# A change to a kernel

A Trainium2 kernel in Tile. Each change is traced through the code before it is run; then its result is given, and at the end why.

## The kernel

This version passes the check below.

~~~python
from contextlib import ExitStack
import concourse.bass as bass
import concourse.tile as tile
from concourse import mybir
from concourse._compat import with_exitstack
from concourse.masks import make_identity, make_upper_triangular
F32 = mybir.dt.float32
AF = mybir.ActivationFunctionType
ALU = mybir.AluOpType
AX = mybir.AxisListType
P = 128
EPS = 1e-5
@with_exitstack
def tile_linear_attention_block(
    ctx: ExitStack,
    tc: tile.TileContext,
    x: bass.AP,
    ln_g: bass.AP,
    ln_b: bass.AP,
    w_qkv: bass.AP,
    b_qkv: bass.AP,
    w_gate: bass.AP,
    b_gate: bass.AP,
    w_proj: bass.AP,
    b_proj: bass.AP,
    u1: bass.AP,
    v1: bass.AP,
    b1: bass.AP,
    u2: bass.AP,
    v2: bass.AP,
    b2: bass.AP,
    out: bass.AP,
):
    nc = tc.nc
    B, T, D = x.shape
    DH = 32
    H = D // DH
    NK = D // P
    HG = P // DH
    FF = v1.shape[1]
    NF = FF // P
    R = u1.shape[1]
    NJ = 4
    BT = NJ * P
    NC = B * T // P
    NBLK = NC // NJ
    SEQ = T // P
    assert D == 512 and R == P and T % BT == 0
    xf = x.flatten_outer_dims()
    of = out.flatten_outer_dims()
    const = ctx.enter_context(tc.tile_pool(name="const", bufs=1))
    xp = ctx.enter_context(tc.tile_pool(name="xp", bufs=16))
    work = ctx.enter_context(tc.tile_pool(name="work", bufs=1))
    psum = ctx.enter_context(tc.tile_pool(name="psum", bufs=1, space=bass.MemoryType.PSUM))
    def bank(name):
        return psum.tile([P, 512], F32, tag="bank", bufs=6, name=name)
    x_of = {}
    def load_x(c):
        t = xp.tile([P, D], F32, tag="x", name=f"x_{c}")
        nc.sync.dma_start(t, xf[bass.ts(c, P), :])
        x_of[c] = t
    def columns(src, n, name):
        t = const.tile([P, n], F32, tag=name, name=name)
        nc.scalar.dma_start(t, src.rearrange("(k p) -> p k", p=P))
        return t
    def weights(src, name, cols=1):
        k, n = src.shape[0] // P, src.shape[1]
        t = const.tile([P, k, n], F32, tag=name, name=name)
        step = max(1, k // 4)
        pieces = []
        for m in range(cols):
            at = slice(m * n // cols, (m + 1) * n // cols)
            for c in range(0, k, step):
                pieces.append(
                    lambda c=c, at=at: nc.sync.dma_start(
                        t[:, c : c + step, at],
                        src[c * P : (c + step) * P, at].rearrange("(k p) n -> p k n", p=P),
                    )
                )
        return t, pieces
    def load(pieces):
        for piece in pieces:
            piece()
    load_x(0)
    g_col = columns(ln_g, NK, "g_col")
    b_col = columns(ln_b, NK, "b_col")
    def row(src, tag, bufs, name):
        t = work.tile([1, D], F32, tag=tag, bufs=bufs, name=name)
        nc.scalar.dma_start(t, src.unsqueeze(0))
        return t
    bg_one = row(b_gate, "a", 4, "bg_one")
    bqkv_one = [row(b_qkv[bass.ts(n, D)], "a", 4, f"bqkv_one_{n}") for n in range(3)]
    bp_one = row(b_proj, "oT", 1, "bp_one")
    b2_one = row(b2, "pT", 1, "b2_one")
    b1_col = columns(b1, NF, "b1_col")
    wg, pieces = weights(w_gate, "wg")
    load(pieces)
    for c in range(1, NJ):
        load_x(c)
    wqkv, pieces = weights(w_qkv, "wqkv", cols=3)
    load(pieces)
    load_x(NJ)
    wp, pieces = weights(w_proj, "wp")
    load(pieces)
    for c in range(NJ + 1, NJ + 2):
        load_x(c)
    u1_sb, pieces = weights(u1, "u1_sb")
    load(pieces)
    v1_sb, pieces = weights(v1, "v1_sb")
    load(pieces)
    u2_sb, pieces = weights(u2, "u2_sb")
    load(pieces)
    v2_sb, pieces = weights(v2, "v2_sb")
    load(pieces)
    ident = const.tile([P, P], F32, tag="ident", name="ident")
    make_identity(nc, ident)
    causal = const.tile([P, P], F32, tag="causal", name="causal")
    make_upper_triangular(nc, causal, val=1.0, diag=True)
    own_head = const.tile([P, P], F32, tag="own_head", name="own_head")
    nc.gpsimd.memset(own_head, 0.0)
    for r in range(HG):
        nc.gpsimd.memset(own_head[r * DH : (r + 1) * DH, r * DH : (r + 1) * DH], 1.0)
    keep = const.tile([P, NK, P + 1], F32, tag="keep", name="keep")
    nc.gpsimd.memset(keep, 1.0)
    nc.gpsimd.memset(keep[:, :, 0:1], 0.0)
    eps_col = const.tile([P, 1], F32, tag="eps_col", name="eps_col")
    nc.gpsimd.memset(eps_col, EPS)
    def new_moments(name):
        return work.tile([P, NJ, nc.vector.BN_AGGR_DIM], F32, tag="mv", bufs=5, name=name)
    def moments(src, mv, j):
        st = work.tile([P, nc.vector.BN_STATS_DIM], F32, tag="st", bufs=4, name="st")
        nc.vector.bn_stats(st, src)
        nc.vector.bn_aggr(mv[:, j, :], st)
    def inverse_deviation(var, tag, name):
        n = var.shape[-1]
        sd = work.tile([P, NJ], F32, tag="sd", bufs=4, name=f"sd_{name}")
        nc.scalar.activation(sd[:, 0:n], var, AF.Sqrt, bias=eps_col)
        rs = work.tile([P, NJ], F32, tag=tag, bufs=5, name=f"{tag}_{name}")
        nc.vector.reciprocal(rs[:, 0:n], sd[:, 0:n])
        return rs[:, 0:n]
    def normalizer(mean, rs, name):
        n = rs.shape[-1]
        shift = work.tile([P, NJ], F32, tag="shift", bufs=6, name=f"shift_{name}")
        nc.vector.scalar_tensor_tensor(shift[:, 0:n], mean, -1.0, rs, ALU.mult, ALU.mult)
        return rs, shift
    def normalized(src, norm, j, name):
        t = work.tile([P, D], F32, tag="xn", bufs=6, name=name)
        rs, shift = norm
        nc.scalar.activation(
            t, src, AF.Identity, scale=rs[:, j : j + 1], bias=shift[:, j : j + 1]
        )
        return t
    def features_first(src, name):
        ps = bank(name)
        for k in range(NK):
            nc.tensor.transpose(ps[:, bass.ts(k, P)], src[:, bass.ts(k, P)], ident)
        return ps.rearrange("p (g t) -> p g t", t=P)
    first_norm = {}
    def first_norm_factors(chunks, mv):
        at = slice(chunks[0] % NJ, chunks[-1] % NJ + 1)
        name = str(chunks[0])
        rs = inverse_deviation(mv[:, at, 1], "rs_o", name)
        norm = normalizer(mv[:, at, 0], rs, f"o{name}")
        inner = work.tile([P, NJ], F32, tag="inner", bufs=2, name=f"inner_{name}")
        inner = inner[:, 0 : len(chunks)]
        nc.vector.tensor_tensor(inner, mv[:, at, 1], rs, ALU.mult)
        nc.vector.tensor_tensor(inner, inner, rs, ALU.mult)
        scale = inverse_deviation(inner, "scale", name)
        for n, c in enumerate(chunks):
            first_norm[c] = norm, n, scale[:, n : n + 1]
    xlT_of = {}
    def normalize_chunk(c):
        norm, n, _ = first_norm[c]
        xl = normalized(x_of[c], norm, n, f"xl_{c}")
        t = work.tile([P, NK, P], F32, tag="xlT", bufs=NJ, name=f"xlT_{c}")
        def transposes():
            nc.scalar.copy(t, features_first(xl, f"ps_xl_{c}"))
            xlT_of[c] = t
        return transposes
    def project(c, w, col, name):
        ps = bank(name)
        for k in range(NK):
            nc.tensor.matmul(
                ps,
                xlT_of[c][:, k, :],
                w[:, k, col : col + D],
                start=(k == 0),
                stop=(k == NK - 1),
            )
        return ps
    def temp(name):
        return work.tile([P, D], F32, tag="tmp", bufs=2, name=name)
    def gate_of(c):
        ps = project(c, wg, 0, f"ps_g_{c}")
        gate = work.tile([P, D], F32, tag="gate", bufs=NJ, name=f"gate_{c}")
        nc.vector.tensor_add(gate, ps, bg_row)
        total = work.tile([P, 1], F32, tag="total", bufs=NJ, name=f"total_{c}")
        nc.scalar.activation(gate, gate, AF.Sigmoid, accum_out=total)
        rg = work.tile([P, 1], F32, tag="rg", bufs=NJ, name=f"rg_{c}")
        return gate, total, rg
    def gate_factor(total, rg):
        nc.vector.tensor_scalar(rg, total, 1.0 / D, EPS, ALU.mult, ALU.add)
        nc.vector.reciprocal(rg, rg)
    def squares_of(c, n, gate, rg):
        ps = project(c, wqkv, n * D, f"ps_qk_{c}_{n}")
        t = temp(f"qk_{c}_{n}")
        nc.vector.scalar_tensor_tensor(
            t, ps, first_norm[c][2], bqkv_row[:, n * D : (n + 1) * D], ALU.mult, ALU.add
        )
        nc.vector.scalar_tensor_tensor(t, t, 0.0, gate, ALU.max, ALU.mult)
        sq = work.tile([P, D], F32, tag="qk"[n], bufs=2, name=f"{'qk'[n]}_{c}")
        nc.scalar.activation(sq, t, AF.Square, scale=rg)
        return sq
    def values_of(c):
        scale = first_norm[c][2]
        ps = project(c, wqkv, 2 * D, f"ps_v_{c}")
        v = work.tile([P, D], F32, tag="v", bufs=2, name=f"v_{c}")
        nc.vector.scalar_tensor_tensor(
            v, ps, scale, bqkv_row[:, 2 * D : 3 * D], ALU.mult, ALU.add
        )
        return v
    state = {"S": None, "sums": None, "bank": None}
    def transposed(c, q, k):
        qT = work.tile([P, NK, P], F32, tag="qT", bufs=2, name=f"qT_{c}")
        kT = work.tile([P, NK, P + 1], F32, tag="kT", bufs=2, name=f"kT_{c}")
        if c % SEQ == 0:
            nc.gpsimd.memset(kT[:, :, 0:1], 0.0)
        else:
            nc.gpsimd.tensor_copy(kT[:, :, 0:1], state["sums"][:, :, P : P + 1])
        nc.scalar.activation(
            kT[:, :, 1 : P + 1], features_first(k, f"ps_kT_{c}"), AF.Identity, bias=eps_col
        )
        nc.scalar.activation(qT, features_first(q, f"ps_qT_{c}"), AF.Identity, bias=eps_col)
        nc.gpsimd.tensor_scalar_add(k, k, EPS)
        sums = work.tile([P, NK, P + 1], F32, tag="sums", bufs=2, name=f"sums_{c}")
        flat = "p g t -> p (g t)"
        nc.vector.tensor_tensor_scan(
            sums.rearrange(flat),
            keep.rearrange(flat),
            kT.rearrange(flat),
            0.0,
            ALU.mult,
            ALU.add,
        )
        state["sums"] = sums
        qs = work.tile([P, NK, P], F32, tag="qsum", name=f"qsum_{c}")
        nc.gpsimd.tensor_mul(qs, qT, sums[:, :, 1 : P + 1])
        return qT, kT, qs
    def scores_of(c, qT, kT):
        ps = [bank(f"ps_a_{c}_{r}") for r in range(HG)]
        for g in range(NK):
            for r in range(HG):
                rows = slice(r * DH, (r + 1) * DH)
                nc.tensor.matmul(
                    ps[r][:, bass.ts(g, P)],
                    kT[rows, g, 1 : P + 1],
                    qT[rows, g, :],
                    start=True,
                    stop=True,
                )
        scores = []
        for r in range(HG):
            a = work.tile([P, NK, P], F32, tag="a", bufs=4, name=f"a_{c}_{r}")
            nc.vector.tensor_tensor(
                a,
                ps[r].rearrange("p (g t) -> p g t", t=P),
                causal.unsqueeze(1).to_broadcast([P, NK, P]),
                ALU.mult,
            )
            scores.append(a)
        return scores
    def inverse_denominators(c, qs):
        back = work.tile([P, H, DH], F32, tag="back", name=f"back_{c}")
        nc.vector.transpose(back.rearrange("p n d -> p (n d)"), qs.rearrange("p g t -> p (g t)"))
        den = work.tile([P, H], F32, tag="den", bufs=2, name=f"den_{c}")
        nc.vector.reduce_sum(den, back, axis=AX.X)
        nc.vector.tensor_scalar_add(den, den, EPS)
        nc.vector.reciprocal(den, den)
        inv = work.tile([P, NK, P], F32, tag="inv", bufs=2, name=f"inv_{c}")
        nc.vector.transpose(
            inv.rearrange("p g t -> p (g t)"), den.unsqueeze(2).to_broadcast([P, H, DH])
        )
        return inv
    def weighted(c, scores, qT, k, v, inv):
        S = state["S"]
        first = c % SEQ == 0
        num = bank(f"ps_n_{c}")
        if not first:
            for g in range(NK):
                nc.tensor.matmul(
                    num[:, bass.ts(g, P)],
                    S[:, g, :],
                    qT[:, g, :],
                    start=(g == 0),
                    stop=False,
                    skip_group_check=True,
                )
        for g in range(NK):
            for r in range(HG):
                h = g * HG + r
                nc.tensor.matmul(
                    num[r * DH : (r + 1) * DH, bass.ts(g, P)],
                    v[:, h * DH : (h + 1) * DH],
                    scores[r][:, g, :],
                    start=first and g == 0,
                    stop=True,
                    skip_group_check=True,
                )
        oT = work.tile([P, NK, P], F32, tag="oT", name=f"oT_{c}")
        nc.vector.tensor_tensor(oT, num.rearrange("p (g t) -> p g t", t=P), inv, ALU.mult)
        if c % SEQ != SEQ - 1:
            if first:
                state["bank"] = psum.tile([P, 512], F32, tag="S", name=f"ps_S_{c}")
            for g in range(NK):
                nc.tensor.matmul(
                    state["bank"][:, bass.ts(g, P)],
                    k[:, bass.ts(g, P)],
                    v[:, bass.ts(g, P)],
                    start=first and g == 0,
                    stop=True,
                    skip_group_check=True,
                )
            new = work.tile([P, NK, P], F32, tag="S", bufs=2, name=f"S_{c}")
            nc.vector.tensor_tensor(
                new,
                state["bank"].rearrange("p (g e) -> p g e", e=P),
                own_head.unsqueeze(1).to_broadcast([P, NK, P]),
                ALU.mult,
            )
            state["S"] = new
        return oT
    def project_out(c, oT, mv):
        ps = bank(f"ps_p_{c}")
        for g in range(NK):
            nc.tensor.matmul(ps, oT[:, g, :], wp[:, g, :], start=(g == 0), stop=(g == NK - 1))
        xt = x_of[c]
        nc.vector.tensor_add(xt, ps, xt)
        moments(xt, mv, c % NJ)
    def feed_forward(b, mv):
        rs = inverse_deviation(mv[:, :, 1], "rs_f", str(b))
        norm = normalizer(mv[:, :, 0], rs, f"f{b}")
        held = {"h": {}}
        x2 = []
        def normalize(j):
            xt = x_of[b * NJ + j]
            x2.append(normalized(xt, norm, j, f"x2_{b}_{j}"))
            nc.gpsimd.tensor_add(xt, xt, b2_row)
        x2T = [work.tile([P, BT], F32, tag=f"x2T{k}", name=f"x2T_{b}_{k}") for k in range(NK)]
        def turn(k):
            ps = bank(f"ps_x2_{b}_{k}")
            for j in range(NJ):
                nc.tensor.transpose(ps[:, bass.ts(j, P)], x2[j][:, bass.ts(k, P)], ident)
            nc.scalar.copy(x2T[k], ps)
        def down():
            ps = bank(f"ps_P_{b}")
            for k in range(NK):
                nc.tensor.matmul(ps, u1_sb[:, k, :], x2T[k], start=(k == 0), stop=(k == NK - 1))
            held["p"] = work.tile([P, BT], F32, tag="pT", name=f"pT_{b}")
            nc.vector.tensor_copy(held["p"], ps)
            held["q"] = psum.tile([P, BT], F32, tag="acc", name=f"ps_Q_{b}")
        def hidden(f):
            ps = bank(f"ps_h_{b}_{f}")
            nc.tensor.matmul(ps, v1_sb[:, 0, bass.ts(f, P)], held["p"], start=True, stop=True)
            h = work.tile([P, BT], F32, tag="h", bufs=3, name=f"h_{b}_{f}")
            nc.scalar.activation(h, ps, AF.Gelu_apprx_tanh, bias=b1_col[:, f : f + 1])
            held["h"][f] = h
        def gather(f):
            nc.tensor.matmul(
                held["q"], u2_sb[:, f, :], held["h"].pop(f), start=(f == 0), stop=(f == NF - 1)
            )
        def both(f):
            if f < NF:
                hidden(f)
            if f >= 2:
                gather(f - 2)
            if f == NF + 1:
                held["qs"] = work.tile([P, BT], F32, tag="qs", name=f"qs_{b}")
                nc.vector.tensor_copy(held["qs"], held["q"])
        def up(j):
            c = b * NJ + j
            ps = bank(f"ps_u_{c}")
            nc.tensor.matmul(ps, held["qs"][:, bass.ts(j, P)], v2_sb[:, 0, :], start=True, stop=True)
            xt = x_of.pop(c)
            nc.vector.tensor_add(xt, ps, xt)
            nc.sync.dma_start(of[bass.ts(c, P), :], xt)
        return [lambda j=j: normalize(j) for j in range(NJ)], (
            [lambda k=k: turn(k) for k in range(NK)]
            + [down]
            + [lambda f=f: both(f) for f in range(NF + 2)]
            + [lambda j=j: up(j) for j in range(NJ)]
        )
    rest = []
    def pump(n):
        for _ in range(min(n, len(rest))):
            rest.pop(0)()
    ones = const.tile([1, P], F32, tag="ones", name="ones")
    nc.gpsimd.memset(ones, 1.0)
    wide = work.tile([P, NK, P], F32, tag="qs", name="wide")
    nc.vector.tensor_copy(wide, b_col.unsqueeze(2).to_broadcast([P, NK, P]))
    bg_row = const.tile([P, D], F32, tag="bg_row", name="bg_row")
    bqkv_row = const.tile([P, 3 * D], F32, tag="bqkv_row", name="bqkv_row")
    bp_row = const.tile([P, D], F32, tag="bp_row", name="bp_row")
    b2_row = const.tile([P, D], F32, tag="b2_row", name="b2_row")
    def spread(to, one, name):
        ps = bank(name)
        nc.tensor.matmul(ps, ones, one, start=True, stop=True)
        nc.vector.tensor_copy(to, ps)
    def fold_norm(n):
        cols = slice(n * D, (n + 1) * D)
        ps = bank(f"ps_b_{n}")
        nc.tensor.matmul(ps, ones, bqkv_one[n], start=True, stop=False)
        for k in range(NK):
            nc.tensor.matmul(ps, wide[:, k, :], wqkv[:, k, cols], start=False, stop=(k == NK - 1))
        nc.vector.tensor_copy(bqkv_row[:, cols], ps)
        for k in range(NK):
            nc.vector.tensor_scalar_mul(wqkv[:, k, cols], wqkv[:, k, cols], g_col[:, k : k + 1])
    mv = new_moments("mv_0")
    gates = {}
    spread(bg_row, bg_one, "ps_bg")
    for c in range(NJ):
        moments(x_of[c], mv, c)
        first_norm_factors([c], mv)
        normalize_chunk(c)()
        gates[c] = gate_of(c)
    for c in range(NJ):
        gate_factor(*gates[c][1:])
    for n in range(3):
        fold_norm(n)
    spread(bp_row, bp_one, "ps_bp")
    spread(b2_row, b2_one, "ps_b2")
    mv_first = mv_second = None
    ready = None
    waiting = []
    for c in range(NC + 1):
        b, j = divmod(c, NJ)
        live = c < NC
        def spare():
            if waiting:
                waiting.pop(0)()
        if live:
            gate, total, rg = gates[c] if c in gates else gate_of(c)
        if ready is not None:
            q_, k_, v_, qT, kT, qs = ready
            scores = scores_of(c - 1, qT, kT)
            inv = inverse_denominators(c - 1, qs)
        if live:
            if c not in gates:
                gate_factor(total, rg)
            q = squares_of(c, 0, gate, rg)
        spare()
        pump(1)
        if ready is not None:
            oT = weighted(c - 1, scores, qT, k_, v_, inv)
        if live:
            k = squares_of(c, 1, gate, rg)
        else:
            pump(2)
        spare()
        if ready is not None:
            if (c - 1) % NJ == 0:
                mv_second = new_moments(f"mv2_{b}")
            nc.gpsimd.tensor_add(x_of[c - 1], x_of[c - 1], bp_row)
            project_out(c - 1, oT, mv_second)
        turn = None
        if live:
            v = values_of(c)
            spare()
            n = c + NJ
            if n < NC:
                if j == 0:
                    mv_first = new_moments(f"mv_{b + 1}")
                moments(x_of[n], mv_first, j)
                if j == NJ - 1:
                    first_norm_factors(range(n - j, n + 1), mv_first)
            if NJ <= c + 1 < NC:
                turn = normalize_chunk(c + 1)
            if c + 6 < NC:
                load_x(c + 6)
        if c > NJ and j == 1:
            rest += ahead
        pump(6)
        if live:
            if turn is not None:
                turn()
            qT, kT, qs = transposed(c, q, k)
            ready = q, k, v, qT, kT, qs
        if c >= NJ and j == 0:
            waiting, ahead = feed_forward(b - 1, mv_second)
            spare()
    while waiting:
        waiting.pop(0)()
    rest += ahead
    pump(len(rest))
_INS = [
    "L0_attn_x",
    "L0_attn_ln_g",
    "L0_attn_ln_b",
    "L0_attn_W_qkv",
    "L0_attn_b_qkv",
    "L0_attn_W_gate",
    "L0_attn_b_gate",
    "L0_attn_W_proj",
    "L0_attn_b_proj",
    "L0_ffn_U1",
    "L0_ffn_V1",
    "L0_ffn_b1",
    "L0_ffn_U2",
    "L0_ffn_V2",
    "L0_ffn_b2",
]
_OUTS = [((4, 2048, 512), "float32")]
def kernel(**inputs):
    import numpy as _np
    import concourse.bacc as _bacc
    import concourse.tile as _tile
    from concourse import mybir as _mybir
    from concourse.bass_utils import run_bass_kernel_spmd as _run
    nc = _bacc.Bacc("TRN2", target_bir_lowering=False, num_devices=1)
    arrays, args = {}, []
    for name in _INS:
        a = _np.ascontiguousarray(inputs[name])
        arrays[f"in_{name}_dram"] = a
        args.append(
            nc.dram_tensor(
                f"in_{name}_dram", a.shape, _mybir.dt.from_np(a.dtype), kind="ExternalInput"
            ).ap()
        )
    for i, (shape, dtype) in enumerate(_OUTS):
        dt = _mybir.dt.from_np(_np.dtype(dtype))
        args.append(nc.dram_tensor(f"out_{i}_dram", shape, dt, kind="ExternalOutput").ap())
    with _tile.TileContext(nc) as tc:
        tile_linear_attention_block(tc, *args)
    r = _run(nc, [arrays], core_ids=[0])
    got = tuple(r.results[0][f"out_{i}_dram"] for i in range(len(_OUTS)))
    return got[0]
~~~

## The check

Each version is built for the chip and then run in the instruction-level simulator with its race detector on. The run must end, and the outputs must be finite and agree with the reference within bounds. A version can fail by a data race, a semaphore race, a deadlock, NaN or inf, wrong values, a read of memory that it has not written, or a refusal by the build. The simulator fills memory that was never written with NaN and refuses most reads of bytes that still belong to an earlier tile. Tile gives a tile its slot at its first write; tiles of one tag take their slots in the order in which the code first writes them, while other ready work may be reordered; a deadlock over slots is found when the kernel is built.

## Change 1, to the kernel above

~~~diff
--- before.py
+++ after.py
@@ -49,9 +49,10 @@
     xf = x.flatten_outer_dims()
     of = out.flatten_outer_dims()
     const = ctx.enter_context(tc.tile_pool(name="const", bufs=1))
-    xp = ctx.enter_context(tc.tile_pool(name="xp", bufs=16))
+    xp = ctx.enter_context(tc.tile_pool(name="xp", bufs=17))
     work = ctx.enter_context(tc.tile_pool(name="work", bufs=1))
     psum = ctx.enter_context(tc.tile_pool(name="psum", bufs=1, space=bass.MemoryType.PSUM))
+    dram = ctx.enter_context(tc.tile_pool(name="dram", bufs=1, space=bass.MemoryType.DRAM))
     def bank(name):
         return psum.tile([P, 512], F32, tag="bank", bufs=6, name=name)
     x_of = {}
@@ -102,7 +103,7 @@
     load_x(NJ)
     wp, pieces = weights(w_proj, "wp")
     load(pieces)
-    for c in range(NJ + 1, NJ + 2):
+    for c in range(NJ + 1, NJ + 3):
         load_x(c)
     u1_sb, pieces = weights(u1, "u1_sb")
     load(pieces)
@@ -144,7 +145,7 @@
         nc.vector.scalar_tensor_tensor(shift[:, 0:n], mean, -1.0, rs, ALU.mult, ALU.mult)
         return rs, shift
     def normalized(src, norm, j, name):
-        t = work.tile([P, D], F32, tag="xn", bufs=6, name=name)
+        t = work.tile([P, D], F32, tag="xn", bufs=2, name=name)
         rs, shift = norm
         nc.scalar.activation(
             t, src, AF.Identity, scale=rs[:, j : j + 1], bias=shift[:, j : j + 1]
@@ -155,6 +156,20 @@
         for k in range(NK):
             nc.tensor.transpose(ps[:, bass.ts(k, P)], src[:, bass.ts(k, P)], ident)
         return ps.rearrange("p (g t) -> p g t", t=P)
+    NQ = P // DH
+    def turned(src, to, name, order="k t"):
+        st = work.tile([P, NQ, P], F32, tag="blocks", bufs=3, name=f"blocks_{name}")
+        nc.vector.transpose(
+            st.rearrange(f"p j ({order}) -> p k j t", t=DH),
+            src.rearrange("p (k j m) -> p k j m", k=NK, m=DH),
+        )
+        dr = dram.tile([P, NQ, P], F32, tag="dr", bufs=6, name=f"dr_{name}")
+        nc.sync.dma_start(dr, st)
+        for i in range(NQ):
+            nc.sync.dma_start(
+                to[:, i].rearrange("p a b -> p (a b)"),
+                dr[i * DH : (i + 1) * DH].rearrange("m j f -> j m f"),
+            )
     first_norm = {}
     def first_norm_factors(chunks, mv):
         at = slice(chunks[0] % NJ, chunks[-1] % NJ + 1)
@@ -172,17 +187,21 @@
     def normalize_chunk(c):
         norm, n, _ = first_norm[c]
         xl = normalized(x_of[c], norm, n, f"xl_{c}")
-        t = work.tile([P, NK, P], F32, tag="xlT", bufs=NJ, name=f"xlT_{c}")
-        def transposes():
-            nc.scalar.copy(t, features_first(xl, f"ps_xl_{c}"))
-            xlT_of[c] = t
-        return transposes
+        t = work.tile([P, NQ, DH, NK], F32, tag="xlT", bufs=NJ, name=f"xlT_{c}")
+        xlT_of[c] = t
+        if c < NJ:
+            ps = features_first(xl, f"ps_xl_{c}")
+            nc.scalar.copy(
+                t.rearrange("p i t k -> p k (i t)"), ps
+            )
+        else:
+            turned(xl, t, f"xl_{c}", "t k")
     def project(c, w, col, name):
         ps = bank(name)
         for k in range(NK):
             nc.tensor.matmul(
                 ps,
-                xlT_of[c][:, k, :],
+                xlT_of[c][:, :, :, k].rearrange("p i t -> p (i t)"),
                 w[:, k, col : col + D],
                 start=(k == 0),
                 stop=(k == NK - 1),
@@ -220,18 +239,28 @@
         )
         return v
     state = {"S": None, "sums": None, "bank": None}
-    def transposed(c, q, k):
-        qT = work.tile([P, NK, P], F32, tag="qT", bufs=2, name=f"qT_{c}")
+    def turn_queries(c, q):
+        nc.scalar.activation(q, q, AF.Identity, bias=eps_col)
+        qT = work.tile([P, NQ, NK, DH], F32, tag="qT", bufs=2, name=f"qT_{c}")
+        turned(q, qT, f"q_{c}")
+        return qT
+    def turn_keys(c, k):
+        t = work.tile([P, NQ, NK, DH], F32, tag="kq", name=f"kq_{c}")
+        turned(k, t, f"k_{c}")
+        nc.gpsimd.tensor_scalar_add(k, k, EPS)
+        return t
+    def sums_of(c, kq, qT):
         kT = work.tile([P, NK, P + 1], F32, tag="kT", bufs=2, name=f"kT_{c}")
         if c % SEQ == 0:
             nc.gpsimd.memset(kT[:, :, 0:1], 0.0)
         else:
             nc.gpsimd.tensor_copy(kT[:, :, 0:1], state["sums"][:, :, P : P + 1])
         nc.scalar.activation(
-            kT[:, :, 1 : P + 1], features_first(k, f"ps_kT_{c}"), AF.Identity, bias=eps_col
-        )
-        nc.scalar.activation(qT, features_first(q, f"ps_qT_{c}"), AF.Identity, bias=eps_col)
-        nc.gpsimd.tensor_scalar_add(k, k, EPS)
+            kT[:, :, 1 : P + 1].rearrange("p k (i t) -> p k i t", t=DH),
+            kq.rearrange("p i k t -> p k i t"),
+            AF.Identity,
+            bias=eps_col,
+        )
         sums = work.tile([P, NK, P + 1], F32, tag="sums", bufs=2, name=f"sums_{c}")
         flat = "p g t -> p (g t)"
         nc.vector.tensor_tensor_scan(
@@ -244,8 +273,12 @@
         )
         state["sums"] = sums
         qs = work.tile([P, NK, P], F32, tag="qsum", name=f"qsum_{c}")
-        nc.gpsimd.tensor_mul(qs, qT, sums[:, :, 1 : P + 1])
-        return qT, kT, qs
+        nc.gpsimd.tensor_mul(
+            qs.rearrange("p k (i t) -> p k i t", t=DH),
+            qT.rearrange("p i k t -> p k i t"),
+            sums[:, :, 1 : P + 1].rearrange("p k (i t) -> p k i t", t=DH),
+        )
+        return kT, qs
     def scores_of(c, qT, kT):
         ps = [bank(f"ps_a_{c}_{r}") for r in range(HG)]
         for g in range(NK):
@@ -254,7 +287,7 @@
                 nc.tensor.matmul(
                     ps[r][:, bass.ts(g, P)],
                     kT[rows, g, 1 : P + 1],
-                    qT[rows, g, :],
+                    qT[rows, :, g, :],
                     start=True,
                     stop=True,
                 )
@@ -290,7 +323,7 @@
                 nc.tensor.matmul(
                     num[:, bass.ts(g, P)],
                     S[:, g, :],
-                    qT[:, g, :],
+                    qT[:, :, g, :],
                     start=(g == 0),
                     stop=False,
                     skip_group_check=True,
@@ -340,21 +373,22 @@
         rs = inverse_deviation(mv[:, :, 1], "rs_f", str(b))
         norm = normalizer(mv[:, :, 0], rs, f"f{b}")
         held = {"h": {}}
-        x2 = []
+        x2T = work.tile([P, NJ, NQ, NK, DH], F32, tag="x2T", name=f"x2T_{b}")
         def normalize(j):
             xt = x_of[b * NJ + j]
-            x2.append(normalized(xt, norm, j, f"x2_{b}_{j}"))
+            x2 = normalized(xt, norm, j, f"x2_{b}_{j}")
             nc.gpsimd.tensor_add(xt, xt, b2_row)
-        x2T = [work.tile([P, BT], F32, tag=f"x2T{k}", name=f"x2T_{b}_{k}") for k in range(NK)]
-        def turn(k):
-            ps = bank(f"ps_x2_{b}_{k}")
-            for j in range(NJ):
-                nc.tensor.transpose(ps[:, bass.ts(j, P)], x2[j][:, bass.ts(k, P)], ident)
-            nc.scalar.copy(x2T[k], ps)
+            turned(x2, x2T[:, j], f"x2_{b}_{j}")
         def down():
             ps = bank(f"ps_P_{b}")
             for k in range(NK):
-                nc.tensor.matmul(ps, u1_sb[:, k, :], x2T[k], start=(k == 0), stop=(k == NK - 1))
+                nc.tensor.matmul(
+                    ps,
+                    u1_sb[:, k, :],
+                    x2T[:, :, :, k, :].rearrange("p j i t -> p (j i) t"),
+                    start=(k == 0),
+                    stop=(k == NK - 1),
+                )
             held["p"] = work.tile([P, BT], F32, tag="pT", name=f"pT_{b}")
             nc.vector.tensor_copy(held["p"], ps)
             held["q"] = psum.tile([P, BT], F32, tag="acc", name=f"ps_Q_{b}")
@@ -384,8 +418,7 @@
             nc.vector.tensor_add(xt, ps, xt)
             nc.sync.dma_start(of[bass.ts(c, P), :], xt)
         return [lambda j=j: normalize(j) for j in range(NJ)], (
-            [lambda k=k: turn(k) for k in range(NK)]
-            + [down]
+            [down]
             + [lambda f=f: both(f) for f in range(NF + 2)]
             + [lambda j=j: up(j) for j in range(NJ)]
         )
@@ -420,15 +453,17 @@
     for c in range(NJ):
         moments(x_of[c], mv, c)
         first_norm_factors([c], mv)
-        normalize_chunk(c)()
+        normalize_chunk(c)
         gates[c] = gate_of(c)
+    mv_first = new_moments("mv_1")
+    moments(x_of[NJ], mv_first, 0)
     for c in range(NJ):
         gate_factor(*gates[c][1:])
     for n in range(3):
         fold_norm(n)
     spread(bp_row, bp_one, "ps_bp")
     spread(b2_row, b2_one, "ps_b2")
-    mv_first = mv_second = None
+    mv_second = None
     ready = None
     waiting = []
     for c in range(NC + 1):
@@ -439,6 +474,8 @@
                 waiting.pop(0)()
         if live:
             gate, total, rg = gates[c] if c in gates else gate_of(c)
+            if NJ <= c + 1 < NC:
+                normalize_chunk(c + 1)
         if ready is not None:
             q_, k_, v_, qT, kT, qs = ready
             scores = scores_of(c - 1, qT, kT)
@@ -447,42 +484,38 @@
             if c not in gates:
                 gate_factor(total, rg)
             q = squares_of(c, 0, gate, rg)
-        spare()
         pump(1)
         if ready is not None:
             oT = weighted(c - 1, scores, qT, k_, v_, inv)
         if live:
+            qT = turn_queries(c, q)
             k = squares_of(c, 1, gate, rg)
         else:
             pump(2)
-        spare()
         if ready is not None:
             if (c - 1) % NJ == 0:
                 mv_second = new_moments(f"mv2_{b}")
             nc.gpsimd.tensor_add(x_of[c - 1], x_of[c - 1], bp_row)
             project_out(c - 1, oT, mv_second)
-        turn = None
         if live:
+            kq = turn_keys(c, k)
             v = values_of(c)
-            spare()
-            n = c + NJ
+            n = c + NJ + 1
             if n < NC:
-                if j == 0:
-                    mv_first = new_moments(f"mv_{b + 1}")
-                moments(x_of[n], mv_first, j)
-                if j == NJ - 1:
-                    first_norm_factors(range(n - j, n + 1), mv_first)
-            if NJ <= c + 1 < NC:
-                turn = normalize_chunk(c + 1)
-            if c + 6 < NC:
-                load_x(c + 6)
+                if n % NJ == 0:
+                    mv_first = new_moments(f"mv_{n // NJ}")
+                moments(x_of[n], mv_first, n % NJ)
+                if n % NJ == NJ - 1:
+                    first_norm_factors(range(n + 1 - NJ, n + 1), mv_first)
+            if c + 7 < NC:
+                load_x(c + 7)
         if c > NJ and j == 1:
             rest += ahead
-        pump(6)
+        pump(3)
+        spare()
+        pump(2)
         if live:
-            if turn is not None:
-                turn()
-            qT, kT, qs = transposed(c, q, k)
+            kT, qs = sums_of(c, kq, qT)
             ready = q, k, v, qT, kT, qs
         if c >= NJ and j == 0:
             waiting, ahead = feed_forward(b - 1, mv_second)
~~~

### Trace

1. Hunks in order.
   - `xp` goes from 16 to 17 buffers, and a DRAM pool is added.
   - One more early `load_x`, so chunks 0..6 are loaded up front.
   - Tag `xn` goes from 6 to 2 buffers.
   - New `turned`: a 32×32 block transpose on VectorE into `blocks` (3), a DMA to `dr` (6), four DMAs back.
   - `normalize_chunk` writes `xlT` as [P, NQ, DH, NK], and `project` reads it strided.
   - `transposed` is split into `turn_queries`, `turn_keys` (new tag `kq`) and `sums_of`.
   - `scores_of` and `weighted` read `qT[rows, :, g, :]` and `qT[:, :, g, :]`.
   - `feed_forward` has one `x2T` tile [P, NJ, NQ, NK, DH]. `normalize(j)` fills plane j, the `turn` closures go, and `ahead` starts with `down`.
   - The prologue takes `mv_1` moments of chunk 4.
   - In the main loop three `spare()` calls are removed and one is added between `pump(3)` and `pump(2)`; moments run at c+5, loads at c+7, and `normalize_chunk(c + 1)` moves up.

2. Is the layout of `turned` right? With token 32i+t and feature 128k+32j+m, the input at partition 32i+t is `p k j m`. The block transpose gives partition 32i+m, position (k, j, t), stored as `st[32i+m, j, (k t)]`. The DMA back takes `dr[i*DH:(i+1)*DH]` as `m j f -> j m f`, so row j*32+m lands on partition 32j+m, feature 128k+32j+m of group k. That is features-first, and token 32i+t sits at `to[:, i, k, t]`. The order "t k" gives `to[:, i, t, k]`, which matches `xlT`. The values agree.

3. Are the partition rules kept? On the SBUF side `to[:, i]` has 128 partitions in dim 0, and the split j, m is on the DRAM side. The SBUF page of the Trainium skill says partitions come from dim 0 alone; that holds here. The two DMA sides have shapes [128, 128] and [4, 32, 128], with equal counts in the same order. Whether the builder wants equal ranks is not printed.

4. Do the flattened views exist? `xlT[:, :, :, k]` has strides 128 for i and 4 for t; 32·4 = 128, so `(i t)` merges. For `x2T[:, :, :, k, :]`, j has stride 512 and i has 128; 4·128 = 512, so `(j i)` merges and t stays a separate dim. The matmul streams 16·32 = 512 columns, one bank.

5. Does SBUF hold it? Growth is xp +2 KiB, blocks +6, kq +2, xn −8, so +2 KiB. The x2T total is unchanged: 4·512·4 = 8 KiB against four tiles of 2 KiB.
   - FF is not printed; taking 2048, NF = 16, the large const tiles are 60 KiB of weights, 12 of rows, 2 of `keep` and 2 of 128-wide masks and ones: 76.
   - xp is now 34.
   - Large work tiles: a 8, oT 2, pT 2, xn 4, xlT 8, tmp 4, gate 8, q, k, v 12, qT, kT, sums 12, qsum 2, back 2, inv 4, S 4, x2T 8, h 6, qs 2, blocks 6, kq 2: 96.
   - The sum is 206 KiB = 210944 bytes. Small tiles padded to 32 bytes add about 1856 (mv 160, st 128, sd 128, rs_o, rs_f and scale 480, shift 192, inner 64, total and rg 256, den 128, column tiles 160, the odd column of kT, sums, keep 160). That gives 212800, against about 208 KiB. It fits, narrowly, on that FF.

6. Are the first-norm factors there in time? The prologue gives moments of chunk 4. c=0 takes n=5, c=1 n=6, c=2 n=7, where `n % NJ == NJ - 1` computes factors for 4..7. `normalize_chunk(4)` runs at c=3. In the middle, c=6 computes 8..11 and c=7 normalizes 8. At the end n stops at 63, and `normalize_chunk(63)` runs at c=62. Loads reach c+7, ahead of c+5. Closed by `range(NJ + 1, NJ + 3)` and `load_x(c + 7)`.

7. Slots: the `xlT` slot of chunk 0 is next written at c=3, after `values_of(0)` at c=0. `xn` with 2 buffers is read by each transpose right after its write. `x2` no longer outlives `normalize`. No cycle shows.

8. Now the queue of closures: is every plane of `x2T` written before `down` reads it? At c=4 (j=0) the tail runs `waiting, ahead = feed_forward(b - 1, mv_second)` and the unchanged `spare()`, so `normalize(0)` is issued. Three closures remain in `waiting`.

9. At c=5 (j=1) the former code had three `spare()` calls before `rest += ahead`: after `squares_of(c, 0, ...)`, after the second squares, and after `values_of`. All three are deleted. The first `pump(1)` finds `rest` empty. Then `if c > NJ and j == 1: rest += ahead` still fires, and `pump(3)` follows before the one new `spare()`. The three popped are `down`, `both(0)` and `both(1)`.

10. `down` reads `x2T[:, :, :, k, :]` over all j = 0..3. Only plane 0 has been written. Plane 1 is written by the `spare()` after this `pump(3)`, plane 2 at c=6, plane 3 at c=7. Could Tile reorder the writes ahead? Its dependencies follow the code's order, so the later writes wait on the read as WAR. Nothing else writes planes 1..3: `turned(x2, x2T[:, j], ...)` is the only writer.

11. What is in those bytes? Tag `x2T` has one buffer and this is its first tile, b=0; its slot had no earlier owner under that tag. So 3/4 of the moving operand is memory never written, NaN in the simulator. In block 1, at c=9, planes 1..3 would be those of block 0's tile. Only block 15, drained by `while waiting` before `rest += ahead`, is filled in time.

12. Remaining places: `up(3)` of block 0 pops at c=8, after `normalize(3)` at c=7, so no key error arises; load 17 at c=10 follows it. The `kq` tile is written by DMA at c and read in `sums_of(c)`.

13. The certain fault on every schedule is `down` at c=5 reading three unwritten planes of `x2T`. NaN would follow from it in `pT_0`, but the read itself comes first. The unprinted shape check on the DMA pair is only possible. The forecast is a read of memory that was never written.

Verdict before the run: it reads memory that it has not written, or goes out of bounds (chance of passing: 4 in 100).

### Result

The version read memory that it had not written, or went out of bounds.

~~~text
RuntimeError: Attempt to read data for sbuf tensor x2T_0_1009 (id: 221) accessed memory that's partially uninitialized
~~~

## Trying a fix

Steps 9 to 11 found this fault: `x2T_0` in the message is block 0's tile, read by `down` with planes 1 to 3 unwritten. A repair must issue `normalize(3)` before `ahead` is queued, yet finish `up(0)` before `load_x(17)` needs its slot.

~~~diff
--- before.py
+++ after.py
@@ -510,5 +510,6 @@
             if c + 7 < NC:
                 load_x(c + 7)
-        if c > NJ and j == 1:
+        spare()
+        if c > NJ and j == 2:
             rest += ahead
         pump(3)
~~~

Planes 1 and 2 are now issued at c=5 and plane 3 at c=6, just before `ahead` is queued, so `down` reads four written planes. With NF likely 16, `ahead` holds 23 closures; 5, 6, 6 and 6 are popped from c=6 to c=9, before load 17 at c=10 needs a slot. No tile is added. What remains is a value or race fault in `turned` that the first stop hid. Chance of passing: 85 in 100.

The patched version passed the check.

The pass bears out the cause; the patched version was not run on a chip. It cures the fault, at the price of one restored `spare()`, a tighter spread of planes and `ahead` queued one step of `c` later. "A repair must issue `normalize(3)` before `ahead` is queued" is too strong: before `down` is popped is enough. The line `bufs=17` does make `load_x(17)` wait for a slot that an `up` closure frees; that `up(0)` must also come before it in the code is not shown. The 23 closures rest on an unprinted FF. Untested: `j == 0` alone, popping `down` at c=8.

## Why change 1 failed

Tile orders a read only after writes that the code has already issued, so each producer closure must be popped before the consumer that reads its plane. In the passing kernel three `spare()` calls at j=1 emptied `waiting` before `rest += ahead`; change 1 removed that protection. By the code, a chip would be harmed too (not run): block 0 would multiply leftover SBUF bytes.

The trace in hindsight. Steps 8 to 11 decided it and hold: the closure count at c=4 and c=5, then the single writer of planes 1 to 3. The recounts also hold: 206 KiB plus 1856 bytes is 212800 against about 208 KiB, and `up(3)` of block 0 is the 23rd closure, popped at c=8 in the failing version. Both rest on FF = 2048, a value the code does not print. The doubts over space and over unequal ranks in the `m j f -> j m f` DMA were settled for building by the first run, which built and reached the read. The patched version keeps those lines and passes, so the layout argued in step 2 is borne out as well. No second fault showed.

To carry over. When a change moves or deletes calls that drain a queue of producer closures, count by hand how many producers have run when the first consumer closure is popped, especially if several small tiles became one tile filled in planes.
